# A change to a kernel

A Trainium2 kernel in Tile. Each change is traced through the code before it is run; then its result is given, and at the end why.

## The inputs

The reference program's inputs, by name, type and shape:

~~~text
L0_attn_x: float32 [2, 2048, 256]
L0_attn_means: float32 [8, 256]
L0_attn_prompt_weight: float32 [16, 256]
L0_attn_x_proj_weight: float32 [64, 256]
L0_attn_dt_projs_weight: float32 [256, 32]
L0_attn_dt_projs_bias: float32 [256]
L0_attn_A_logs: float32 [256, 16]
L0_attn_Ds: float32 [256]
L0_ffn_w_gate: float32 [256, 8]
L0_ffn_w1: float32 [8, 256, 512]
L0_ffn_w3: float32 [8, 256, 512]
L0_ffn_w2: float32 [8, 512, 256]
~~~

## The kernel

This version passes the check below.

~~~python
from contextlib import ExitStack
import concourse.bass as bass
import concourse.tile as tile
from concourse import mybir
from concourse._compat import with_exitstack
from concourse.ap import dram_disjoint_views
from concourse.masks import make_identity, make_upper_triangular
F32 = mybir.dt.float32
BF16 = mybir.dt.bfloat16
I32 = mybir.dt.int32
AF = mybir.ActivationFunctionType
ALU = mybir.AluOpType
AX = mybir.AxisListType
PSUM = bass.MemoryType.PSUM
DRAM = bass.MemoryType.DRAM
P = 128
CH = 512
LN_EPS = 1e-5
NORM_EPS_SQ = 1e-24
LOWEST = -3.0e38
LOG1P = (
    1.0, -0.4999989, 0.33329666, -0.24951167, 0.19661018,
    -0.15263274, 0.105329506, -0.056269526, 0.019487686, -0.0031639994,
)
@with_exitstack
def scan_moe_kernel(
    ctx: ExitStack,
    tc: tile.TileContext,
    x: bass.AP,
    means: bass.AP,
    prompt_wT: bass.AP,
    x_proj_wT: bass.AP,
    dt_wT: bass.AP,
    dt_bias: bass.AP,
    a_logs: bass.AP,
    ds_: bass.AP,
    w_gate: bass.AP,
    w_all: bass.AP,
    out: bass.AP,
):
    nc = tc.nc
    B, L, D = x.shape
    K = means.shape[0]
    NS = prompt_wT.shape[1]
    R = dt_wT.shape[0]
    E = w_gate.shape[1]
    H = w_all.shape[2] // (3 * D // P)
    J = L // P
    ND = D // P
    NH = H // P
    NCH = L // CH
    JC = CH // P
    XP = R + 2 * NS
    TS = 256
    TI = TS // P
    NT = (2 * B * L - E) // TS + E
    BJ = B * J
    assert K == E == 8 and R == 32 and L % CH == 0 and H == CH
    NQ = 4
    Q = NS // NQ
    G = P // Q
    assert Q * G == P and G == 32
    cst = ctx.enter_context(tc.tile_pool(name="cst", bufs=1))
    tok = ctx.enter_context(tc.tile_pool(name="tok", bufs=8))
    lst = ctx.enter_context(tc.tile_pool(name="lst", bufs=4))
    sml = ctx.enter_context(tc.tile_pool(name="sml", bufs=1))
    pre = ctx.enter_context(tc.tile_pool(name="pre", bufs=4))
    prep = ctx.enter_context(tc.tile_pool(name="prep", bufs=2))
    scn = ctx.enter_context(tc.tile_pool(name="scn", bufs=2))
    wts = ctx.enter_context(tc.tile_pool(name="wts", bufs=2))
    ffn = ctx.enter_context(tc.tile_pool(name="ffn", bufs=2))
    ps_s = ctx.enter_context(tc.tile_pool(name="ps_s", bufs=1, space=PSUM))
    ps_t = ctx.enter_context(tc.tile_pool(name="ps_t", bufs=2, space=PSUM))
    ps_h = ctx.enter_context(tc.tile_pool(name="ps_h", bufs=1, space=PSUM))
    ps_m = ctx.enter_context(tc.tile_pool(name="ps_m", bufs=2, space=PSUM))
    dram = ctx.enter_context(tc.tile_pool(name="dram", bufs=1, space=DRAM))
    lg_all = cst.tile([P, BJ, E], F32, name="lg_all")
    slot = [cst.tile([P, BJ], I32, name=f"slot{k}") for k in range(2)]
    tile_e = cst.tile([P, NT], I32, name="tile_e")
    line_of = [cst.tile([P, J], I32, name=f"line_of{b}") for b in range(B)]
    token_of = cst.tile([P, NT * TI], I32, name="token_of")
    first = [cst.tile([K, NCH], F32, name=f"first{b}") for b in range(B)]
    last = [cst.tile([K, NCH], F32, name=f"last{b}") for b in range(B)]
    ROWS = B * L + TS
    xn_d = dram.tile([ROWS, D], F32, name="xn")
    share_d = dram.tile([ROWS, 4], F32, name="share")
    acc_d = dram.tile([ROWS, D], F32, name="acc")
    bc_d = [
        [dram.tile([2 * NS, CH], F32, name=f"bc{b}_{c}") for c in range(NCH)] for b in range(B)
    ]
    x_rows = [x[b].rearrange("(p j) d -> p j d", j=J) for b in range(B)]
    def load_x(b: int, j0: int, pool=tok):
        xt = pool.tile([P, JC, D], F32, tag="tok", name="xt")
        nc.sync.dma_start(xt, x_rows[b][:, j0 : j0 + JC, :])
        return xt
    xts = [load_x(b, j0) for b in range(B) for j0 in range(0, J, JC)]
    ident = cst.tile([P, P], F32, name="ident")
    make_identity(nc, ident)
    before = cst.tile([P, P], F32, name="before")
    make_upper_triangular(nc, before, val=1.0, diag=False)
    ones = cst.tile([P, P], F32, name="ones")
    nc.vector.memset(ones, 1.0)
    mask = cst.tile([P, G], F32, name="mask")
    nc.vector.tensor_reduce(mask, ident.rearrange("p (t n) -> p t n", n=Q), AX.X, ALU.add)
    idx_l = cst.tile([P, BJ, K], F32, name="idx_l")
    nc.gpsimd.iota(
        idx_l, pattern=[[0, BJ], [1, K]], base=-K, channel_multiplier=0,
        allow_small_or_imprecise_dtypes=True,
    )
    BK = B * K
    idx_m = cst.tile([P, BK, J], F32, name="idx_m")
    nc.gpsimd.iota(
        idx_m.rearrange("p (b k) j -> p b k j", b=B), pattern=[[0, B], [1, K], [0, J]], base=-K,
        channel_multiplier=0, allow_small_or_imprecise_dtypes=True,
    )
    keep = cst.tile([P, BK, J], F32, name="keep")
    nc.vector.memset(keep, 1.0)
    nc.vector.memset(keep[:, :, 0:1], 0.0)
    keep2 = cst.tile([P, E, BJ], F32, name="keep2")
    nc.vector.memset(keep2, 1.0)
    nc.vector.memset(keep2[:, :, 0:1], 0.0)
    idx_t = cst.tile([P, NT], F32, name="idx_t")
    nc.gpsimd.iota(
        idx_t, pattern=[[1, NT]], base=0, channel_multiplier=0,
        allow_small_or_imprecise_dtypes=True,
    )
    idx_p = cst.tile([P, 2, P], BF16, name="idx_p")
    nc.gpsimd.iota(
        idx_p, pattern=[[0, 2], [1, P]], base=0, channel_multiplier=0,
        allow_small_or_imprecise_dtypes=True,
    )
    token = cst.tile([P, BJ], I32, name="token")
    nc.gpsimd.iota(
        token.rearrange("p (b j) -> p b j", b=B), pattern=[[L, B], [1, J]], base=1,
        channel_multiplier=J,
    )
    parts = cst.tile([P, BJ, 2], F32, name="parts")
    for i, (op, by) in enumerate(((ALU.logical_shift_right, 6), (ALU.bitwise_and, 63))):
        part = cst.tile([P, BJ], I32, name=f"part{i}")
        nc.vector.tensor_scalar(part, token, by, None, op)
        nc.vector.tensor_copy(parts[:, :, i], part)
    spare = cst.tile([P, TI], F32, name="spare")
    nc.gpsimd.iota(
        spare, pattern=[[P, TI]], base=B * L + 1, channel_multiplier=1,
        allow_small_or_imprecise_dtypes=True,
    )
    zero = cst.tile([P, D], F32, name="zero")
    nc.vector.memset(zero, 0.0)
    te8 = cst.tile([P, NT], F32, name="te8")
    at = cst.tile([K, CH], F32, name="at")
    nc.gpsimd.iota(
        at, pattern=[[1, CH]], base=0, channel_multiplier=0, allow_small_or_imprecise_dtypes=True
    )
    begins = cst.tile([K, NCH], F32, name="begins")
    nc.gpsimd.iota(
        begins, pattern=[[-CH, NCH]], base=0, channel_multiplier=0,
        allow_small_or_imprecise_dtypes=True,
    )
    mrow = sml.tile([K, D], F32, tag="mrow", name="mrow")
    nc.sync.dma_start(mrow, means)
    rhs16 = cst.tile([P, ND, G], F32, name="rhs16")
    nc.vector.memset(rhs16, 0.0)
    nc.sync.dma_start(rhs16[:, :, K : K + E], w_gate.rearrange("(h p) e -> p h e", p=P))
    pwT = cst.tile([P, ND, NS], F32, name="pwT")
    nc.sync.dma_start(pwT, prompt_wT.rearrange("(h p) s -> p h s", p=P))
    xpT = cst.tile([P, ND, XP], F32, name="xpT")
    nc.sync.dma_start(xpT, x_proj_wT.rearrange("(h p) c -> p h c", p=P))
    dtT = cst.tile([R, D], F32, name="dtT")
    nc.sync.dma_start(dtT, dt_wT)
    bias = cst.tile([P, ND], F32, name="bias")
    nc.sync.dma_start(bias, dt_bias)
    dcol = cst.tile([P, ND], F32, name="dcol")
    nc.sync.dma_start(dcol, ds_)
    na = cst.tile([P, ND, NS], F32, name="na")
    nc.sync.dma_start(na, a_logs)
    diag = cst.tile([P, ND, P], F32, name="diag")
    for h in range(ND):
        nc.vector.tensor_scalar(diag[:, h, :], ident, dcol[:, h : h + 1], None, ALU.mult)
    nc.sync.dma_start(acc_d[0 : B * L, :], x.rearrange("b l d -> (b l) d"))
    for i in range(TI):
        own = slice(B * L + i * P, B * L + (i + 1) * P)
        nc.sync.dma_start(xn_d[own, :], zero)
        nc.sync.dma_start(acc_d[own, :], zero)
        nc.sync.dma_start(share_d[own, :], zero[:, 0:4])
    def rsqrt(r, v, shape):
        s = sml.tile(shape, F32, tag="rs_s", name="rs_s")
        nc.scalar.activation(s, v, AF.Sqrt)
        nc.vector.reciprocal(r, s)
        t = sml.tile(shape, F32, tag="rs_t", name="rs_t")
        nc.vector.tensor_mul(t, v, r)
        nc.vector.tensor_mul(t, t, r)
        nc.vector.tensor_scalar(t, t, -0.5, 1.5, ALU.mult, ALU.add)
        nc.vector.tensor_mul(r, r, t)
    msq = cst.tile([K, 1], F32, name="msq")
    mjunk = sml.tile([K, D], F32, tag="mn", name="mjunk")
    nc.scalar.activation(mjunk, mrow, AF.Square, accum_out=msq)
    nc.vector.tensor_scalar_max(msq, msq, NORM_EPS_SQ)
    mr = cst.tile([K, 1], F32, name="mr")
    rsqrt(mr, msq, [K, 1])
    mn = sml.tile([K, D], F32, tag="mn", name="mn")
    nc.vector.tensor_scalar(mn, mrow, mr, None, ALU.mult)
    mT = cst.tile([P, ND, K], F32, name="mT")
    for h in range(ND):
        pt = ps_m.tile([P, 2, K], F32, tag="m", name="pt_m")
        nc.tensor.transpose(pt[:, 0, :], mn[:, h * P : (h + 1) * P], ident[:K, :K])
        nc.tensor.transpose(pt[:, 1, :], mrow[:, h * P : (h + 1) * P], ident[:K, :K])
        nc.vector.tensor_copy(rhs16[:, h, 0:K], pt[:, 0, :])
        nc.vector.tensor_copy(mT[:, h, :], pt[:, 1, :])
    cp = cst.tile([K, XP], F32, name="cp")
    nc.vector.memset(cp, 0.0)
    pc = ps_m.tile([K, NS], F32, tag="m", name="pc")
    for h in range(ND):
        nc.tensor.matmul(pc, lhsT=mT[:, h, :], rhs=pwT[:, h, :], start=h == 0, stop=h == ND - 1)
    nc.vector.tensor_copy(cp[:, R + NS :], pc)
    nc.scalar.activation(na, na, AF.Exp)
    nc.vector.tensor_scalar_mul(na, na, -1.0)
    def over(v, last_dim):
        return v.unsqueeze(2).to_broadcast([P, v.shape[1], last_dim])
    def first_of_max(v, tag):
        n = v.shape[1]
        m = sml.tile([P, n], F32, tag=f"m{tag}", name="fm_m")
        nc.vector.tensor_reduce(m, v, AX.X, ALU.max)
        c = sml.tile([P, n, K], F32, tag="fm_c", name="fm_c")
        nc.vector.tensor_tensor(c, v, over(m, K), ALU.is_equal)
        nc.vector.tensor_mul(c, c, idx_l[:, 0:n, :])
        i = sml.tile([P, n], F32, tag=f"i{tag}", name="fm_i")
        nc.vector.tensor_reduce(i, c, AX.X, ALU.min)
        return m, i
    def list_tokens(places, parts, width: int, tag: str):
        pl = ps_m.tile([P, 2, width], F32, tag="m", name="pl")
        cols = []
        for k, place in enumerate(places):
            n = place.shape[1]
            fs = []
            for what, op, by in (("lo", ALU.bitwise_and, P - 1), ("hi", ALU.logical_shift_right, 7)):
                v = sml.tile([P, n], I32, tag=f"{tag}i", name="v")
                nc.vector.tensor_scalar(v, place, by, None, op)
                f = sml.tile([P, n], F32, tag=f"{tag}{what}{k}", name="f")
                nc.vector.tensor_copy(f, v)
                fs.append(f)
            cols += [(fs, i) for i in range(n)]
        for m, ((lo, hi), i) in enumerate(cols):
            one = lst.tile([P, P], BF16, tag="one", name="one")
            nc.vector.tensor_scalar(one, idx_p[:, 0, :], lo[:, i : i + 1], None, ALU.is_equal)
            num = lst.tile([P, 2, width], BF16, tag=f"num{tag}", name="num")
            nc.vector.scalar_tensor_tensor(
                num, idx_p[:, :, 0:width], hi[:, i : i + 1],
                parts[:, i, :].unsqueeze(2).to_broadcast([P, 2, width]), ALU.is_equal, ALU.mult,
            )
            nc.tensor.matmul(
                pl.rearrange("p a q -> p (a q)"), lhsT=one, rhs=num.rearrange("p a q -> p (a q)"),
                start=m == 0, stop=m == len(cols) - 1,
            )
        hi = sml.tile([P, width], F32, tag=f"{tag}h", name="hi")
        nc.vector.tensor_scalar_mul(hi, pl[:, 0, :], 64.0)
        tokens = sml.tile([P, width], F32, tag=f"{tag}t", name="tokens")
        nc.vector.tensor_add(tokens, hi, pl[:, 1, :])
        return tokens
    sc = cst.tile([P, BJ, K], F32, name="sc")
    def normalize(b: int, xts):
        st = sml.tile([P, J, 6], F32, tag="st", name="st")
        for j in range(J):
            nc.vector.bn_stats(st[:, j, :], xts[j // JC][:, j % JC, :])
        nm = sml.tile([P, J], F32, tag="nm", name="nm")
        nc.vector.tensor_add(nm, st[:, :, 1], st[:, :, 4])
        nc.vector.tensor_scalar_mul(nm, nm, -0.5)
        df = sml.tile([P, J], F32, tag="df", name="df")
        nc.vector.tensor_sub(df, st[:, :, 1], st[:, :, 4])
        nc.vector.tensor_mul(df, df, df)
        ve = sml.tile([P, J], F32, tag="ve", name="ve")
        nc.vector.tensor_add(ve, st[:, :, 2], st[:, :, 5])
        nc.vector.scalar_tensor_tensor(df, df, D / 4.0, ve, ALU.mult, ALU.add)
        nc.vector.tensor_scalar(ve, df, 1.0 / D, LN_EPS, ALU.mult, ALU.add)
        rstd = sml.tile([P, J], F32, tag="rstd", name="rstd")
        rsqrt(rstd, ve, [P, J])
        psc = ps_h.tile([P, CH], F32, tag="h1", name="psc")
        for j0 in range(0, J, JC):
            xn = xts[j0 // JC]
            for i in range(JC):
                j = j0 + i
                nc.vector.tensor_scalar(
                    xn[:, i, :], xn[:, i, :], nm[:, j : j + 1], rstd[:, j : j + 1],
                    ALU.add, ALU.mult,
                )
            nc.sync.dma_start(
                xn_d[b * L : (b + 1) * L, :].rearrange("(p j) d -> p j d", j=J)[:, j0 : j0 + JC, :],
                xn,
            )
            xnT = prep.tile([P, ND, CH], F32, tag="dl", name="xnT")
            for h in range(ND):
                pt = ps_m.tile([P, JC, P], F32, tag="m", name="pt_x")
                for i in range(JC):
                    nc.tensor.transpose(pt[:, i, :], xn[:, i, h * P : (h + 1) * P], ident)
                nc.scalar.copy(xnT[:, h, :], pt.rearrange("p i t -> p (i t)"))
            r0 = j0 // JC * G
            for h in range(ND):
                nc.tensor.matmul(
                    psc[r0 : r0 + G, :], lhsT=rhs16[:, h, :], rhs=xnT[:, h, :],
                    start=h == 0, stop=h == ND - 1,
                )
        scT = scn.tile([P, CH], F32, tag="ht", name="scT", bufs=3)
        nc.scalar.copy(scT, psc)
        pb = ps_h.tile([P, JC, JC, G], F32, tag="h3", name="pb")
        for i in range(JC):
            nc.tensor.transpose(
                pb[:, i, :, :].rearrange("p a c -> p (a c)"), scT[:, i * P : (i + 1) * P], ident
            )
        ssq = sml.tile([P, J], F32, tag="ssq", name="ssq")
        nc.vector.tensor_mul(ssq, df, rstd)
        nc.vector.tensor_mul(ssq, ssq, rstd)
        nc.vector.tensor_scalar_max(ssq, ssq, NORM_EPS_SQ)
        rn = sml.tile([P, J], F32, tag="rn", name="rn")
        rsqrt(rn, ssq, [P, J])
        by_token = pb.rearrange("p i a c -> p a i c")
        nc.vector.tensor_tensor(
            sc[:, b * J : (b + 1) * J, :].rearrange("p (a i) k -> p a i k", i=JC),
            by_token[:, :, :, 0:K],
            over(rn, K).rearrange("p (a i) k -> p a i k", i=JC), ALU.mult,
        )
        nc.vector.tensor_copy(
            lg_all[:, b * J : (b + 1) * J, :].rearrange("p (a i) e -> p a i e", i=JC),
            by_token[:, :, :, K : K + E],
        )
    def sort_tokens():
        _, bk = first_of_max(sc, "b")
        oh = sml.tile([P, BK, J], F32, tag="oh1", name="oh")
        nc.vector.tensor_tensor(
            oh.rearrange("p (b k) j -> p b k j", b=B), idx_m.rearrange("p (b k) j -> p b k j", b=B),
            bk.rearrange("p (b j) -> p b j", b=B).unsqueeze(2).to_broadcast([P, B, K, J]),
            ALU.is_equal,
        )
        cum = sml.tile([P, BK, J], F32, tag="cum2", name="cum")
        nc.vector.tensor_tensor_scan(
            cum.rearrange("p k j -> p (k j)"), keep.rearrange("p k j -> p (k j)"),
            oh.rearrange("p k j -> p (k j)"), 0.0, ALU.mult, ALU.add,
        )
        tot = sml.tile([P, BK], F32, tag="tot", name="tot")
        nc.vector.tensor_copy(tot, cum[:, :, J - 1])
        pn = ps_m.tile([P, 2 * BK + B], F32, tag="m", name="pn")
        nc.tensor.matmul(pn[:, 0:BK], lhsT=before, rhs=tot, start=True, stop=True)
        nc.tensor.matmul(pn[:, BK : 2 * BK], lhsT=ones, rhs=tot, start=True, stop=True)
        for b in range(B):
            nc.tensor.matmul(
                pn[0:K, 2 * BK + b : 2 * BK + b + 1], lhsT=tot[:, b * K : (b + 1) * K],
                rhs=ones[:, 0:1], start=True, stop=True,
            )
        cnt = sml.tile([P, BK], F32, tag="cnt", name="cnt")
        nc.vector.tensor_copy(cnt, pn[:, BK : 2 * BK])
        base = sml.tile([P, BK], F32, tag="base", name="base")
        for b in range(B):
            own = slice(b * K, (b + 1) * K)
            nc.vector.tensor_tensor_scan(
                base[:, own], ones[:, 0:K], cnt[:, own], 0.0, ALU.mult, ALU.add
            )
        nc.vector.tensor_sub(base, base, cnt)
        nc.vector.scalar_tensor_tensor(base, base, -1.0, pn[:, 0:BK], ALU.add, ALU.add)
        cntT = sml.tile([K, B], F32, tag="cntT", name="cntT")
        nc.vector.tensor_copy(cntT, pn[0:K, 2 * BK : 2 * BK + B])
        po = ps_m.tile([K, B], F32, tag="m", name="po")
        nc.tensor.matmul(po, lhsT=before[0:K, 0:K], rhs=cntT, start=True, stop=True)
        fst = sml.tile([K, B], F32, tag="fst", name="fst")
        nc.vector.tensor_copy(fst, po)
        nc.vector.tensor_tensor(cum, cum, over(base, J), ALU.add)
        nc.vector.tensor_mul(cum, cum, oh)
        posf = sml.tile([P, BJ], F32, tag="posf", name="posf")
        nc.vector.tensor_reduce(
            posf.rearrange("p (b j) -> p b j", b=B),
            cum.rearrange("p (b k) j -> p b j k", b=B), AX.X, ALU.add,
        )
        pos = sml.tile([P, BJ], I32, tag="pos", name="pos")
        nc.vector.tensor_copy(pos, posf)
        for b in range(B):
            nc.vector.tensor_scalar(first[b], begins, fst[:, b : b + 1], None, ALU.add)
            nc.vector.tensor_scalar(last[b], first[b], cntT[:, b : b + 1], None, ALU.add)
        return pos
    def list_rows(b: int, pos):
        own = slice(b * J, (b + 1) * J)
        tokens = list_tokens([pos[:, own]], parts[:, own, :], J, "s")
        nc.vector.tensor_scalar(line_of[b], tokens, -1.0, None, ALU.add)
    def route():
        lg = lg_all
        m1, i1 = first_of_max(lg, "1")
        oh1 = sml.tile([P, BJ, E], F32, tag="oh1", name="oh1")
        nc.vector.tensor_tensor(oh1, idx_l, over(i1, E), ALU.is_equal)
        nc.vector.scalar_tensor_tensor(lg, oh1, LOWEST, lg, ALU.mult, ALU.add)
        m2, i2 = first_of_max(lg, "2")
        oh2 = sml.tile([P, BJ, E], F32, tag="oh2", name="oh2")
        nc.vector.tensor_tensor(oh2, idx_l, over(i2, E), ALU.is_equal)
        both = sml.tile([P, E, BJ], F32, tag="at", name="both")
        nc.vector.tensor_add(both.rearrange("p e j -> p j e"), oh1, oh2)
        cum = sml.tile([P, E, BJ], F32, tag="cum2", name="cum2")
        nc.vector.tensor_tensor_scan(
            cum.rearrange("p e j -> p (e j)"), keep2.rearrange("p e j -> p (e j)"),
            both.rearrange("p e j -> p (e j)"), 0.0, ALU.mult, ALU.add,
        )
        tot = sml.tile([P, E], F32, tag="tot2", name="tot2")
        nc.vector.tensor_copy(tot, cum[:, :, BJ - 1])
        pn = ps_m.tile([P, 2 * E], F32, tag="m", name="pn2")
        nc.tensor.matmul(pn[:, 0:E], lhsT=before, rhs=tot, start=True, stop=True)
        nc.tensor.matmul(pn[:, E:], lhsT=ones, rhs=tot, start=True, stop=True)
        n_i = sml.tile([P, E], I32, tag="n_i", name="n_i")
        nc.vector.tensor_scalar(n_i, pn[:, E:], float(TS - 1), None, ALU.add)
        nc.vector.tensor_scalar(
            n_i, n_i, TS.bit_length() - 1, None, ALU.logical_shift_right
        )
        nt = sml.tile([P, E], F32, tag="nt", name="nt")
        nc.vector.tensor_copy(nt, n_i)
        end = sml.tile([P, E], F32, tag="end", name="end")
        nc.vector.tensor_tensor_scan(end, ones[:, 0:E], nt, 0.0, ALU.mult, ALU.add)
        base = sml.tile([P, E], F32, tag="base2", name="base2")
        nc.vector.tensor_sub(base, end, nt)
        nc.vector.tensor_scalar(base, base, float(TS), -1.0, ALU.mult, ALU.add)
        nc.vector.tensor_add(base, base, pn[:, 0:E])
        nc.vector.tensor_tensor(cum, cum, over(base, BJ), ALU.add)
        for oh, s in ((oh1, slot[0]), (oh2, slot[1])):
            at = sml.tile([P, BJ, E], F32, tag="at", name="at_slot")
            nc.vector.tensor_mul(at, oh, cum.rearrange("p e j -> p j e"))
            sf = sml.tile([P, BJ], F32, tag="sf", name="sf")
            nc.vector.tensor_reduce(sf, at, AX.X, ALU.add)
            nc.vector.tensor_copy(s, sf)
        tokens = list_tokens(slot, parts, NT * TI, "e")
        none = sml.tile([P, NT, TI], F32, tag="none", name="none")
        nc.vector.tensor_scalar(
            none, tokens.rearrange("p (t i) -> p t i", i=TI), 0.0, None, ALU.is_equal
        )
        nc.vector.tensor_mul(none, none, spare.unsqueeze(1).to_broadcast([P, NT, TI]))
        nc.vector.scalar_tensor_tensor(
            token_of, tokens, -1.0, none.rearrange("p t i -> p (t i)"), ALU.add, ALU.add
        )
        ge = sml.tile([P, NT, E], F32, tag="ge", name="ge")
        nc.vector.tensor_tensor(
            ge, over(idx_t, E), end.unsqueeze(1).to_broadcast([P, NT, E]), ALU.is_ge
        )
        te = sml.tile([P, NT], F32, tag="te", name="te")
        nc.vector.tensor_reduce(te, ge, AX.X, ALU.add)
        nc.vector.tensor_scalar_min(te, te, float(E - 1))
        nc.vector.tensor_copy(tile_e, te)
        nc.vector.tensor_scalar(te8, te, -float(E), None, ALU.add)
        share = sml.tile([P, BJ, 4], F32, tag="share", name="share")
        nc.vector.tensor_copy(share[:, :, 0], i1)
        nc.vector.tensor_copy(share[:, :, 3], i2)
        nc.vector.tensor_sub(m2, m2, m1)
        nc.scalar.activation(m2, m2, AF.Exp)
        nc.vector.tensor_scalar_add(m1, m2, 1.0)
        nc.vector.reciprocal(m1, m1)
        nc.vector.tensor_mul(share[:, :, 1], m2, m1)
        nc.vector.tensor_sub(share[:, :, 2], m1, share[:, :, 1])
        for b in range(B):
            nc.sync.dma_start(
                share_d[b * L : (b + 1) * L, :].rearrange("(p j) c -> p j c", j=J),
                share[:, b * J : (b + 1) * J, :],
            )
    def prepare_scan(b: int, c: int):
        xs = pre.tile([P, JC, D], F32, tag="tok", name="xs")
        for i in range(JC):
            q = c * JC + i
            nc.gpsimd.indirect_dma_start(
                out=xs[:, i, :], out_offset=None, in_=xn_d,
                in_offset=bass.IndirectOffsetOnAxis(ap=line_of[b][:, q : q + 1], axis=0),
            )
        u = pre.tile([P, ND, CH], F32, tag="tok", name="u")
        for h in range(ND):
            pt = ps_m.tile([P, JC, P], F32, tag="m", name="pt_u")
            for i in range(JC):
                nc.tensor.transpose(pt[:, i, :], xs[:, i, h * P : (h + 1) * P], ident)
            nc.scalar.copy(u[:, h, :], pt.rearrange("p i t -> p (i t)"))
        member = scn.tile([K, CH], F32, tag="ht", name="member", bufs=3)
        nc.vector.tensor_scalar(member, at, first[b][:, c : c + 1], None, ALU.is_ge)
        nc.vector.scalar_tensor_tensor(
            member, at, last[b][:, c : c + 1], member, ALU.is_lt, ALU.mult
        )
        px = ps_m.tile([XP, CH], F32, tag="m", name="px")
        for h in range(ND):
            nc.tensor.matmul(px, lhsT=xpT[:, h, :], rhs=u[:, h, :], start=h == 0, stop=False)
        nc.tensor.matmul(px, lhsT=cp, rhs=member, start=False, stop=True)
        xd = prep.tile([XP, CH], F32, tag="xd", name="xd")
        nc.scalar.copy(xd, px)
        nc.sync.dma_start(bc_d[b][c], xd[R:XP, :])
        zs = []
        for q in range(NQ):
            z = scn.tile([P, CH // G, G], F32, tag=f"z{q}", name="z", bufs=1)
            rows = bc_d[b][c][NS + q * Q : NS + (q + 1) * Q, :]
            nc.sync.dma_start(
                z.rearrange("p a t -> p (a t)"),
                rows.unsqueeze(0).to_broadcast([G, Q, CH]),
            )
            nc.vector.tensor_mul(z, z, mask.unsqueeze(1).to_broadcast([P, CH // G, G]))
            zs.append(z)
        dl = prep.tile([P, ND, CH], F32, tag="dl", name="dl")
        e = pre.tile([P, ND, CH], F32, tag="tok", name="e")
        r = pre.tile([P, ND, CH], F32, tag="tok", name="r")
        for h in range(ND):
            pd = ps_m.tile([P, CH], F32, tag="m", name="pd")
            nc.tensor.matmul(
                pd, lhsT=dtT[:, h * P : (h + 1) * P], rhs=xd[0:R, :], start=True, stop=True
            )
            nc.scalar.activation(e[:, h, :], pd, AF.Abs, bias=bias[:, h : h + 1])
            nc.scalar.activation(r[:, h, :], pd, AF.Relu, bias=bias[:, h : h + 1])
        nc.scalar.activation(e, e, AF.Exp, scale=-1.0)
        nc.vector.tensor_scalar(dl, e, LOG1P[-1], None, ALU.mult)
        for k in LOG1P[-2::-1]:
            nc.vector.scalar_tensor_tensor(dl, dl, k, e, ALU.add, ALU.mult)
        nc.vector.tensor_add(dl, dl, r)
        du = prep.tile([P, ND, CH], F32, tag="du", name="du")
        nc.vector.tensor_mul(du, dl, u)
        return u, zs, dl, du
    carry = cst.tile([P, NQ, ND, Q], F32, name="carry")
    def begin_piece(b: int, c: int, u):
        ys = []
        for h in range(ND):
            y = ps_s.tile([P, JC, P], F32, tag=f"y{h}", name=f"y{h}")
            for i in range(JC):
                nc.tensor.matmul(
                    y[:, i, :], lhsT=u[:, h, i * P : (i + 1) * P], rhs=diag[:, h, :],
                    start=i == 0, stop=False, skip_group_check=True,
                )
            ys.append(y)
        return ys
    def load_b(b: int, c: int, q: int):
        bt = scn.tile([P, Q, CH], F32, tag="b", name="bt")
        nc.sync.dma_start(bt, bc_d[b][c][q * Q : (q + 1) * Q, :].partition_broadcast(P))
        return bt
    def scan_states(b: int, c: int, q: int, h: int, ys, zs, dl, du, bt):
        hs = scn.tile([P, CH, Q], F32, tag="hs", name="hs")
        for i in range(Q):
            n = q * Q + i
            da = scn.tile([P, CH], F32, tag="da", name="da", bufs=4)
            nc.scalar.activation(da, dl[:, h, :], AF.Exp, scale=na[:, h, n : n + 1])
            bu = scn.tile([P, CH], F32, tag="bu", name="bu", bufs=4)
            nc.vector.tensor_mul(bu, du[:, h, :], bt[:, i, :])
            start = carry[:, q, h, i : i + 1] if c else 0.0
            nc.vector.tensor_tensor_scan(hs[:, :, i], da, bu, start, ALU.mult, ALU.add)
        if c < NCH - 1:
            nc.scalar.copy(carry[:, q, h, :], hs[:, CH - 1, :])
        for i in range(JC):
            pt = ps_t.tile([P, P // G, P], F32, tag="t", name="pt_s")
            for j in range(P // G):
                t0 = i * P + j * G
                nc.tensor.transpose(
                    pt[:, j, :], hs[:, t0 : t0 + G, :].rearrange("p t n -> p (t n)"), ident
                )
            ht = scn.tile([P, P // G, P], F32, tag="ht", name="ht", bufs=3)
            nc.scalar.copy(ht, pt)
            for j in range(P // G):
                nc.tensor.matmul(
                    ys[h][j * G : (j + 1) * G, i, :], lhsT=zs[q][:, i * (P // G) + j, :],
                    rhs=ht[:, j, :], start=False, stop=q == NQ - 1, skip_group_check=True,
                )
    out_rows = out.rearrange("b l d -> (b l) d")
    after = mybir.DependencyInfo(mybir.DependencyClass.Sync, mybir.DependencyReason.DATA)
    adding = []
    def wait_for_adds(ins):
        for other in adding:
            tc.add_manual_dep(ins, other.name, after, reason="rows added")
    def add_rows(to, parts):
        now = []
        for numbers, rows in parts:
            ins = nc.gpsimd.indirect_dma_start(
                out=to, out_offset=bass.IndirectOffsetOnAxis(ap=numbers, axis=0),
                in_=rows, in_offset=None, compute_op=ALU.add,
            ).ins
            for other in now:
                tc.declare_no_dep(ins, other, reason="different rows")
            wait_for_adds(ins)
            now.append(ins)
        adding[:] = now
    def finish_scan(b: int, c: int, ys):
        yt = tok.tile([P, JC, D], F32, tag="tok", name="yt")
        for h in range(ND):
            nc.scalar.copy(yt[:, :, h * P : (h + 1) * P], ys[h])
        add_rows(
            out_rows if (b, c) == (B - 1, NCH - 1) else acc_d,
            [(line_of[b][:, c * JC + i : c * JC + i + 1], yt[:, i, :]) for i in range(JC)],
        )
    def load_tile(t: int):
        e = nc.sync.value_load(tile_e[0:1, t : t + 1], min_val=0, max_val=E - 1)
        w = wts.tile([P, 3 * ND * H], F32, tag="w", name="w_sb")
        nc.sync.dma_start(w, w_all[bass.ds(e, 1), :, :].rearrange("e p c -> p (e c)"))
        xg = ffn.tile([P, TI, D], F32, tag="xg", name="xg_sb")
        for i in range(TI):
            q = t * TI + i
            nc.gpsimd.indirect_dma_start(
                out=xg[:, i, :], out_offset=None, in_=xn_d,
                in_offset=bass.IndirectOffsetOnAxis(ap=token_of[:, q : q + 1], axis=0),
            )
        sh = ffn.tile([P, TI, 4], F32, tag="sh", name="sh", bufs=3)
        for i in range(TI):
            q = t * TI + i
            nc.gpsimd.indirect_dma_start(
                out=sh[:, i, :], out_offset=None, in_=share_d,
                in_offset=bass.IndirectOffsetOnAxis(ap=token_of[:, q : q + 1], axis=0),
            )
        own = ffn.tile([P, TI], F32, tag="own", name="own", bufs=3)
        nc.vector.scalar_tensor_tensor(
            own, sh[:, :, 0], te8[:, t : t + 1], sh[:, :, 2], ALU.is_equal, ALU.mult
        )
        nc.vector.tensor_add(own, own, sh[:, :, 1])
        return w, xg, own
    def tile_up(w, xg, own):
        pt = ps_m.tile([P, ND, TI, P], F32, tag="m", name="pt_g")
        for h in range(ND):
            for i in range(TI):
                nc.tensor.transpose(pt[:, h, i, :], xg[:, i, h * P : (h + 1) * P], ident)
        xT = ffn.tile([P, ND, TS], F32, tag="xT", name="xT")
        nc.scalar.copy(xT, pt.rearrange("p h i t -> p h (i t)"))
        w1, w3 = (
            w[:, k * ND * H : (k + 1) * ND * H].rearrange("p (h f) -> p h f", h=ND)
            for k in range(2)
        )
        g = ffn.tile([P, NH, TS], F32, tag="g", name="g")
        for f0 in range(0, NH, 2):
            p1 = ps_h.tile([P, 2, TS], F32, tag="h1", name="p1_ps")
            p3 = ps_h.tile([P, 2, TS], F32, tag="h3", name="p3_ps")
            for wk, p in ((w1, p1), (w3, p3)):
                for f in range(2):
                    for h in range(ND):
                        nc.tensor.matmul(
                            p[:, f, :], lhsT=wk[:, h, (f0 + f) * P : (f0 + f + 1) * P],
                            rhs=xT[:, h, :], start=h == 0, stop=h == ND - 1,
                        )
            t = ffn.tile([P, 2, TS], F32, tag="t", name="t_sb")
            nc.scalar.activation(t, p1, AF.Tanh, scale=0.5)
            nc.vector.scalar_tensor_tensor(t, t, 1.0, p1, ALU.add, ALU.mult)
            nc.vector.scalar_tensor_tensor(g[:, f0 : f0 + 2, :], t, 0.5, p3, ALU.mult, ALU.mult)
        return g
    def tile_down(t: int, w, own, g):
        w2 = w[:, 2 * ND * H :].rearrange("p (f d) -> p f d", f=NH)
        py = ps_m.tile([P, TI, D], F32, tag="m", name="py")
        for i in range(TI):
            for f in range(NH):
                nc.tensor.matmul(
                    py[:, i, :], lhsT=g[:, f, i * P : (i + 1) * P], rhs=w2[:, f, :],
                    start=f == 0, stop=f == NH - 1,
                )
        yo = tok.tile([P, TI, D], F32, tag="tok", name="yo")
        for i in range(TI):
            nc.scalar.activation(yo[:, i, :], py[:, i, :], AF.Copy, scale=own[:, i : i + 1])
        add_rows(
            acc_d,
            [(token_of[:, t * TI + i : t * TI + i + 1], yo[:, i, :]) for i in range(TI)],
        )
    pending = []
    def unit(t: int):
        if t < NT:
            g = tile_up(*loaded[t])
        if pending:
            p, gp = pending.pop()
            tile_down(p, loaded[p][0], loaded[p][2], gp)
            if p + 2 < NT:
                loaded.append(load_tile(p + 2))
        if t < NT:
            pending.append((t, g))
    pieces = [(b, c) for b in range(B) for c in range(NCH)]
    n_step = len(pieces) * NQ * ND
    last_slot, step, done = n_step - 6, 0, 0
    def experts_beside():
        nonlocal done
        while done <= NT and done * last_slot < step * (NT + 1):
            unit(done)
            done += 1
        if done == NT + 1:
            done += 1
            for r0 in range(0, B * L, L):
                wait_for_adds(
                    nc.sync.dma_start(out_rows[r0 : r0 + L, :], acc_d[r0 : r0 + L, :]).ins
                )
    for b in range(B):
        normalize(b, xts[b * NCH : (b + 1) * NCH])
    pos = sort_tokens()
    list_rows(0, pos)
    route()
    list_rows(1, pos)
    ready = prepare_scan(*pieces[0])
    loaded = [load_tile(0), load_tile(1)]
    for k, (b, c) in enumerate(pieces):
        u, zs, dl, du = ready
        ys = begin_piece(b, c, u)
        for q in range(NQ):
            bt = load_b(b, c, q)
            for h in range(ND):
                scan_states(b, c, q, h, ys, zs, dl, du, bt)
                step += 1
                experts_beside()
            if q == NQ // 2 and k + 1 < len(pieces):
                ready = prepare_scan(*pieces[k + 1])
        finish_scan(b, c, ys)
def kernel(
    L0_attn_x, L0_attn_means, L0_attn_prompt_weight, L0_attn_x_proj_weight,
    L0_attn_dt_projs_weight, L0_attn_dt_projs_bias, L0_attn_A_logs, L0_attn_Ds,
    L0_ffn_w_gate, L0_ffn_w1, L0_ffn_w3, L0_ffn_w2,
):
    import numpy as np
    import concourse.bacc as bacc
    from concourse.bass_utils import run_bass_kernel_spmd
    def columns(v):
        v = np.asarray(v)
        return v.reshape(-1, P, *v.shape[1:]).swapaxes(0, 1)
    def rows(w):
        w = np.asarray(w)
        return w.reshape(w.shape[0], -1, P, w.shape[2]).swapaxes(1, 2).reshape(w.shape[0], P, -1)
    ins = {
        "x": L0_attn_x,
        "means": L0_attn_means,
        "prompt_wT": np.asarray(L0_attn_prompt_weight).T,
        "x_proj_wT": np.asarray(L0_attn_x_proj_weight).T,
        "dt_wT": np.asarray(L0_attn_dt_projs_weight).T,
        "dt_bias": columns(L0_attn_dt_projs_bias),
        "a_logs": columns(L0_attn_A_logs),
        "ds": columns(L0_attn_Ds),
        "w_gate": L0_ffn_w_gate,
        "w_all": np.concatenate([rows(L0_ffn_w1), rows(L0_ffn_w3), rows(L0_ffn_w2)], axis=2),
    }
    ins = {f"in_{k}_dram": np.ascontiguousarray(v) for k, v in ins.items()}
    nc = bacc.Bacc("TRN2", target_bir_lowering=False, num_devices=1)
    args = [
        nc.dram_tensor(k, v.shape, mybir.dt.from_np(v.dtype), kind="ExternalInput").ap()
        for k, v in ins.items()
    ]
    shape = ins["in_x_dram"].shape
    args.append(nc.dram_tensor("out_0_dram", shape, F32, kind="ExternalOutput").ap())
    with tile.TileContext(nc) as tc:
        scan_moe_kernel(tc, *args)
    r = run_bass_kernel_spmd(nc, [ins], core_ids=[0])
    return r.results[0]["out_0_dram"]
~~~

## The check

Each version is built for the chip and then run in the instruction-level simulator with its race detector on. The run must end, and the outputs must be finite and agree with the reference within bounds. A version can fail by a data race, a semaphore race, a deadlock, NaN or inf, wrong values, a read of memory that it has not written, or a refusal by the build. The simulator fills memory that was never written with NaN and refuses most reads of bytes that still belong to an earlier tile. Tile gives a tile its slot at its first write; tiles of one tag take their slots in the order in which the code first writes them, while other ready work may be reordered; a deadlock over slots is found when the kernel is built. The race detector takes semaphore waits and drains, with what follows from them, as order. Queue order serves between TensorE's matmuls and transposes, except in the row-tile case below; on another engine it does not order a compute instruction's write after an earlier compute instruction's read, whatever the distance. It also counts as data races, when nothing orders them, two engines on one PSUM bank and 32-partition quadrant, reads included; two matmuls from different row tiles of one tiling mode into one bank and quadrant; and two Pool instructions in which different Q7 cores both read or both write the same 16 partitions, the cores being counted from each operand's start partition. A wait on an engine's compute instruction covers its earlier compute instructions. Most reads of SBUF or PSUM bytes last written under another tensor's name are refused, padding included.

## Change 1, to the kernel above

~~~diff
--- before.py
+++ after.py
@@ -51,9 +51,9 @@
     NCH = L // CH
     JC = CH // P
     XP = R + 2 * NS
-    TS = 256
-    TI = TS // P
+    TS = P
     NT = (2 * B * L - E) // TS + E
+    SH = 4
     BJ = B * J
     assert K == E == 8 and R == 32 and L % CH == 0 and H == CH
     NQ = 4
@@ -67,7 +67,6 @@
     pre = ctx.enter_context(tc.tile_pool(name="pre", bufs=4))
     prep = ctx.enter_context(tc.tile_pool(name="prep", bufs=2))
     scn = ctx.enter_context(tc.tile_pool(name="scn", bufs=2))
-    wts = ctx.enter_context(tc.tile_pool(name="wts", bufs=2))
     ffn = ctx.enter_context(tc.tile_pool(name="ffn", bufs=2))
     ps_s = ctx.enter_context(tc.tile_pool(name="ps_s", bufs=1, space=PSUM))
     ps_t = ctx.enter_context(tc.tile_pool(name="ps_t", bufs=2, space=PSUM))
@@ -76,22 +75,22 @@
     dram = ctx.enter_context(tc.tile_pool(name="dram", bufs=1, space=DRAM))
     lg_all = cst.tile([P, BJ, E], F32, name="lg_all")
     slot = [cst.tile([P, BJ], I32, name=f"slot{k}") for k in range(2)]
-    tile_e = cst.tile([P, NT], I32, name="tile_e")
+    w_row = cst.tile([P, NT], I32, name="w_row")
     line_of = [cst.tile([P, J], I32, name=f"line_of{b}") for b in range(B)]
-    token_of = cst.tile([P, NT * TI], I32, name="token_of")
+    token_of = cst.tile([P, NT], I32, name="token_of")
     first = [cst.tile([K, NCH], F32, name=f"first{b}") for b in range(B)]
     last = [cst.tile([K, NCH], F32, name=f"last{b}") for b in range(B)]
     ROWS = B * L + TS
-    xn_d = dram.tile([ROWS, D], F32, name="xn")
-    share_d = dram.tile([ROWS, 4], F32, name="share")
+    xn_d = dram.tile([ROWS, D + SH], F32, name="xn")
     acc_d = dram.tile([ROWS, D], F32, name="acc")
     bc_d = [
         [dram.tile([2 * NS, CH], F32, name=f"bc{b}_{c}") for c in range(NCH)] for b in range(B)
     ]
     x_rows = [x[b].rearrange("(p j) d -> p j d", j=J) for b in range(B)]
     def load_x(b: int, j0: int, pool=tok):
-        xt = pool.tile([P, JC, D], F32, tag="tok", name="xt")
-        nc.sync.dma_start(xt, x_rows[b][:, j0 : j0 + JC, :])
+        xt = pool.tile([P, JC, D + SH], F32, tag="tok", name="xt")
+        nc.gpsimd.memset(xt[:, :, D:], 0.0)
+        nc.sync.dma_start(xt[:, :, 0:D], x_rows[b][:, j0 : j0 + JC, :])
         return xt
     xts = [load_x(b, j0) for b in range(B) for j0 in range(0, J, JC)]
     ident = cst.tile([P, P], F32, name="ident")
@@ -139,14 +138,19 @@
         part = cst.tile([P, BJ], I32, name=f"part{i}")
         nc.vector.tensor_scalar(part, token, by, None, op)
         nc.vector.tensor_copy(parts[:, :, i], part)
-    spare = cst.tile([P, TI], F32, name="spare")
-    nc.gpsimd.iota(
-        spare, pattern=[[P, TI]], base=B * L + 1, channel_multiplier=1,
+    spare = cst.tile([P, 1], F32, name="spare")
+    nc.gpsimd.iota(
+        spare, pattern=[[0, 1]], base=B * L + 1, channel_multiplier=1,
         allow_small_or_imprecise_dtypes=True,
     )
-    zero = cst.tile([P, D], F32, name="zero")
+    zero = cst.tile([P, D + SH], F32, name="zero")
     nc.vector.memset(zero, 0.0)
     te8 = cst.tile([P, NT], F32, name="te8")
+    row_p = cst.tile([P, 1], F32, name="row_p")
+    nc.gpsimd.iota(
+        row_p, pattern=[[0, 1]], base=0, channel_multiplier=1, allow_small_or_imprecise_dtypes=True
+    )
+    w_sb = [cst.tile([P, 3 * ND * H], F32, name=f"w{i}") for i in range(2)]
     at = cst.tile([K, CH], F32, name="at")
     nc.gpsimd.iota(
         at, pattern=[[1, CH]], base=0, channel_multiplier=0, allow_small_or_imprecise_dtypes=True
@@ -177,11 +181,8 @@
     for h in range(ND):
         nc.vector.tensor_scalar(diag[:, h, :], ident, dcol[:, h : h + 1], None, ALU.mult)
     nc.sync.dma_start(acc_d[0 : B * L, :], x.rearrange("b l d -> (b l) d"))
-    for i in range(TI):
-        own = slice(B * L + i * P, B * L + (i + 1) * P)
-        nc.sync.dma_start(xn_d[own, :], zero)
-        nc.sync.dma_start(acc_d[own, :], zero)
-        nc.sync.dma_start(share_d[own, :], zero[:, 0:4])
+    nc.sync.dma_start(xn_d[B * L :, :], zero)
+    nc.sync.dma_start(acc_d[B * L :, :], zero[:, 0:D])
     def rsqrt(r, v, shape):
         s = sml.tile(shape, F32, tag="rs_s", name="rs_s")
         nc.scalar.activation(s, v, AF.Sqrt)
@@ -260,7 +261,7 @@
     def normalize(b: int, xts):
         st = sml.tile([P, J, 6], F32, tag="st", name="st")
         for j in range(J):
-            nc.vector.bn_stats(st[:, j, :], xts[j // JC][:, j % JC, :])
+            nc.vector.bn_stats(st[:, j, :], xts[j // JC][:, j % JC, 0:D])
         nm = sml.tile([P, J], F32, tag="nm", name="nm")
         nc.vector.tensor_add(nm, st[:, :, 1], st[:, :, 4])
         nc.vector.tensor_scalar_mul(nm, nm, -0.5)
@@ -273,13 +274,13 @@
         nc.vector.tensor_scalar(ve, df, 1.0 / D, LN_EPS, ALU.mult, ALU.add)
         rstd = sml.tile([P, J], F32, tag="rstd", name="rstd")
         rsqrt(rstd, ve, [P, J])
-        psc = ps_h.tile([P, CH], F32, tag="h1", name="psc")
+        psc = ps_h.tile([P, CH], F32, tag="h0", name="psc")
         for j0 in range(0, J, JC):
             xn = xts[j0 // JC]
             for i in range(JC):
                 j = j0 + i
                 nc.vector.tensor_scalar(
-                    xn[:, i, :], xn[:, i, :], nm[:, j : j + 1], rstd[:, j : j + 1],
+                    xn[:, i, 0:D], xn[:, i, 0:D], nm[:, j : j + 1], rstd[:, j : j + 1],
                     ALU.add, ALU.mult,
                 )
             nc.sync.dma_start(
@@ -300,7 +301,7 @@
                 )
         scT = scn.tile([P, CH], F32, tag="ht", name="scT", bufs=3)
         nc.scalar.copy(scT, psc)
-        pb = ps_h.tile([P, JC, JC, G], F32, tag="h3", name="pb")
+        pb = ps_h.tile([P, JC, JC, G], F32, tag="h1", name="pb")
         for i in range(JC):
             nc.tensor.transpose(
                 pb[:, i, :, :].rearrange("p a c -> p (a c)"), scT[:, i * P : (i + 1) * P], ident
@@ -418,15 +419,10 @@
             sf = sml.tile([P, BJ], F32, tag="sf", name="sf")
             nc.vector.tensor_reduce(sf, at, AX.X, ALU.add)
             nc.vector.tensor_copy(s, sf)
-        tokens = list_tokens(slot, parts, NT * TI, "e")
-        none = sml.tile([P, NT, TI], F32, tag="none", name="none")
-        nc.vector.tensor_scalar(
-            none, tokens.rearrange("p (t i) -> p t i", i=TI), 0.0, None, ALU.is_equal
-        )
-        nc.vector.tensor_mul(none, none, spare.unsqueeze(1).to_broadcast([P, NT, TI]))
-        nc.vector.scalar_tensor_tensor(
-            token_of, tokens, -1.0, none.rearrange("p t i -> p (t i)"), ALU.add, ALU.add
-        )
+        tokens = list_tokens(slot, parts, NT, "e")
+        none = sml.tile([P, NT], F32, tag="none", name="none")
+        nc.vector.tensor_scalar(none, tokens, 0.0, spare, ALU.is_equal, ALU.mult)
+        nc.vector.scalar_tensor_tensor(token_of, tokens, -1.0, none, ALU.add, ALU.add)
         ge = sml.tile([P, NT, E], F32, tag="ge", name="ge")
         nc.vector.tensor_tensor(
             ge, over(idx_t, E), end.unsqueeze(1).to_broadcast([P, NT, E]), ALU.is_ge
@@ -434,9 +430,13 @@
         te = sml.tile([P, NT], F32, tag="te", name="te")
         nc.vector.tensor_reduce(te, ge, AX.X, ALU.add)
         nc.vector.tensor_scalar_min(te, te, float(E - 1))
-        nc.vector.tensor_copy(tile_e, te)
         nc.vector.tensor_scalar(te8, te, -float(E), None, ALU.add)
-        share = sml.tile([P, BJ, 4], F32, tag="share", name="share")
+        held = sml.tile([P, NT], F32, tag="held", name="held")
+        nc.vector.memset(held[:, 0:2], 0.0)
+        nc.vector.tensor_tensor(held[:, 2:], te[:, 2:], te[:, : NT - 2], ALU.is_equal)
+        nc.vector.tensor_scalar(held, held, float(E * P), row_p, ALU.mult, ALU.add)
+        nc.vector.scalar_tensor_tensor(w_row, te, float(P), held, ALU.mult, ALU.add)
+        share = sml.tile([P, BJ, SH], F32, tag="share", name="share")
         nc.vector.tensor_copy(share[:, :, 0], i1)
         nc.vector.tensor_copy(share[:, :, 3], i2)
         nc.vector.tensor_sub(m2, m2, m1)
@@ -447,17 +447,19 @@
         nc.vector.tensor_sub(share[:, :, 2], m1, share[:, :, 1])
         for b in range(B):
             nc.sync.dma_start(
-                share_d[b * L : (b + 1) * L, :].rearrange("(p j) c -> p j c", j=J),
+                xn_d[b * L : (b + 1) * L, D:].rearrange("(p j) c -> p j c", j=J),
                 share[:, b * J : (b + 1) * J, :],
             )
-    def prepare_scan(b: int, c: int):
-        xs = pre.tile([P, JC, D], F32, tag="tok", name="xs")
+    def gather_scan(b: int, c: int):
+        xs = pre.tile([P, JC, D + SH], F32, tag="tok", name="xs")
         for i in range(JC):
             q = c * JC + i
             nc.gpsimd.indirect_dma_start(
                 out=xs[:, i, :], out_offset=None, in_=xn_d,
                 in_offset=bass.IndirectOffsetOnAxis(ap=line_of[b][:, q : q + 1], axis=0),
             )
+        return xs
+    def prepare_scan(b: int, c: int, xs):
         u = pre.tile([P, ND, CH], F32, tag="tok", name="u")
         for h in range(ND):
             pt = ps_m.tile([P, JC, P], F32, tag="m", name="pt_u")
@@ -572,84 +574,72 @@
             out_rows if (b, c) == (B - 1, NCH - 1) else acc_d,
             [(line_of[b][:, c * JC + i : c * JC + i + 1], yt[:, i, :]) for i in range(JC)],
         )
-    def load_tile(t: int):
-        e = nc.sync.value_load(tile_e[0:1, t : t + 1], min_val=0, max_val=E - 1)
-        w = wts.tile([P, 3 * ND * H], F32, tag="w", name="w_sb")
-        nc.sync.dma_start(w, w_all[bass.ds(e, 1), :, :].rearrange("e p c -> p (e c)"))
-        xg = ffn.tile([P, TI, D], F32, tag="xg", name="xg_sb")
-        for i in range(TI):
-            q = t * TI + i
-            nc.gpsimd.indirect_dma_start(
-                out=xg[:, i, :], out_offset=None, in_=xn_d,
-                in_offset=bass.IndirectOffsetOnAxis(ap=token_of[:, q : q + 1], axis=0),
-            )
-        sh = ffn.tile([P, TI, 4], F32, tag="sh", name="sh", bufs=3)
-        for i in range(TI):
-            q = t * TI + i
-            nc.gpsimd.indirect_dma_start(
-                out=sh[:, i, :], out_offset=None, in_=share_d,
-                in_offset=bass.IndirectOffsetOnAxis(ap=token_of[:, q : q + 1], axis=0),
-            )
-        own = ffn.tile([P, TI], F32, tag="own", name="own", bufs=3)
+    w_rows = w_all.rearrange("e p c -> (e p) c")
+    def load_weights(t: int):
+        nc.gpsimd.indirect_dma_start(
+            out=w_sb[t % 2], out_offset=None, in_=w_rows,
+            in_offset=bass.IndirectOffsetOnAxis(ap=w_row[:, t : t + 1], axis=0),
+            bounds_check=E * P - 1, oob_is_err=False,
+        )
+    def load_rows(t: int):
+        xg = ffn.tile([P, D + SH], F32, tag="xg", name="xg_sb", bufs=4)
+        nc.gpsimd.indirect_dma_start(
+            out=xg, out_offset=None, in_=xn_d,
+            in_offset=bass.IndirectOffsetOnAxis(ap=token_of[:, t : t + 1], axis=0),
+        )
+        own = ffn.tile([P, 1], F32, tag="own", name="own", bufs=6)
         nc.vector.scalar_tensor_tensor(
-            own, sh[:, :, 0], te8[:, t : t + 1], sh[:, :, 2], ALU.is_equal, ALU.mult
-        )
-        nc.vector.tensor_add(own, own, sh[:, :, 1])
-        return w, xg, own
-    def tile_up(w, xg, own):
-        pt = ps_m.tile([P, ND, TI, P], F32, tag="m", name="pt_g")
+            own, xg[:, D : D + 1], te8[:, t : t + 1], xg[:, D + 2 : D + 3], ALU.is_equal, ALU.mult
+        )
+        nc.vector.tensor_add(own, own, xg[:, D + 1 : D + 2])
+        return xg, own
+    def tile_up(t: int, xg):
+        pt = ps_m.tile([P, ND, P], F32, tag="m", name="pt_g")
         for h in range(ND):
-            for i in range(TI):
-                nc.tensor.transpose(pt[:, h, i, :], xg[:, i, h * P : (h + 1) * P], ident)
+            nc.tensor.transpose(pt[:, h, :], xg[:, h * P : (h + 1) * P], ident)
         xT = ffn.tile([P, ND, TS], F32, tag="xT", name="xT")
-        nc.scalar.copy(xT, pt.rearrange("p h i t -> p h (i t)"))
-        w1, w3 = (
-            w[:, k * ND * H : (k + 1) * ND * H].rearrange("p (h f) -> p h f", h=ND)
-            for k in range(2)
-        )
+        nc.scalar.copy(xT, pt)
+        ps = []
+        for i in range(2):
+            wk = w_sb[t % 2][:, i * ND * H : (i + 1) * ND * H].rearrange("p (h f) -> p h f", h=ND)
+            p = ps_h.tile([P, NH, TS], F32, tag=f"h{i}", name=f"p{i}_ps")
+            for f in range(NH):
+                for h in range(ND):
+                    nc.tensor.matmul(
+                        p[:, f, :], lhsT=wk[:, h, f * P : (f + 1) * P], rhs=xT[:, h, :],
+                        start=h == 0, stop=h == ND - 1,
+                    )
+            ps.append(p)
+        s = ffn.tile([P, NH, TS], F32, tag="t", name="t_sb")
+        nc.scalar.activation(s, ps[0], AF.Tanh, scale=0.5)
+        nc.vector.scalar_tensor_tensor(s, s, 1.0, ps[0], ALU.add, ALU.mult)
         g = ffn.tile([P, NH, TS], F32, tag="g", name="g")
-        for f0 in range(0, NH, 2):
-            p1 = ps_h.tile([P, 2, TS], F32, tag="h1", name="p1_ps")
-            p3 = ps_h.tile([P, 2, TS], F32, tag="h3", name="p3_ps")
-            for wk, p in ((w1, p1), (w3, p3)):
-                for f in range(2):
-                    for h in range(ND):
-                        nc.tensor.matmul(
-                            p[:, f, :], lhsT=wk[:, h, (f0 + f) * P : (f0 + f + 1) * P],
-                            rhs=xT[:, h, :], start=h == 0, stop=h == ND - 1,
-                        )
-            t = ffn.tile([P, 2, TS], F32, tag="t", name="t_sb")
-            nc.scalar.activation(t, p1, AF.Tanh, scale=0.5)
-            nc.vector.scalar_tensor_tensor(t, t, 1.0, p1, ALU.add, ALU.mult)
-            nc.vector.scalar_tensor_tensor(g[:, f0 : f0 + 2, :], t, 0.5, p3, ALU.mult, ALU.mult)
+        nc.vector.scalar_tensor_tensor(g, s, 0.5, ps[1], ALU.mult, ALU.mult)
         return g
-    def tile_down(t: int, w, own, g):
-        w2 = w[:, 2 * ND * H :].rearrange("p (f d) -> p f d", f=NH)
-        py = ps_m.tile([P, TI, D], F32, tag="m", name="py")
-        for i in range(TI):
-            for f in range(NH):
-                nc.tensor.matmul(
-                    py[:, i, :], lhsT=g[:, f, i * P : (i + 1) * P], rhs=w2[:, f, :],
-                    start=f == 0, stop=f == NH - 1,
-                )
-        yo = tok.tile([P, TI, D], F32, tag="tok", name="yo")
-        for i in range(TI):
-            nc.scalar.activation(yo[:, i, :], py[:, i, :], AF.Copy, scale=own[:, i : i + 1])
-        add_rows(
-            acc_d,
-            [(token_of[:, t * TI + i : t * TI + i + 1], yo[:, i, :]) for i in range(TI)],
-        )
+    def tile_down(t: int, own, g):
+        w2 = w_sb[t % 2][:, 2 * ND * H :].rearrange("p (f d) -> p f d", f=NH)
+        py = ps_m.tile([P, D], F32, tag="m", name="py")
+        for f in range(NH):
+            nc.tensor.matmul(
+                py, lhsT=g[:, f, :], rhs=w2[:, f, :], start=f == 0, stop=f == NH - 1
+            )
+        yo = ffn.tile([P, D], F32, tag="yo", name="yo", bufs=3)
+        nc.scalar.activation(yo, py, AF.Copy, scale=own)
+        add_rows(acc_d, [(token_of[:, t : t + 1], yo)])
     pending = []
     def unit(t: int):
         if t < NT:
-            g = tile_up(*loaded[t])
+            xg, own = loaded[t]
+            g = tile_up(t, xg)
+            if t + 3 < NT:
+                loaded.append(load_rows(t + 3))
         if pending:
-            p, gp = pending.pop()
-            tile_down(p, loaded[p][0], loaded[p][2], gp)
+            p, own_p, gp = pending.pop()
+            tile_down(p, own_p, gp)
             if p + 2 < NT:
-                loaded.append(load_tile(p + 2))
+                load_weights(p + 2)
         if t < NT:
-            pending.append((t, g))
+            pending.append((t, own, g))
     pieces = [(b, c) for b in range(B) for c in range(NCH)]
     n_step = len(pieces) * NQ * ND
     last_slot, step, done = n_step - 6, 0, 0
@@ -668,10 +658,15 @@
         normalize(b, xts[b * NCH : (b + 1) * NCH])
     pos = sort_tokens()
     list_rows(0, pos)
+    xs = gather_scan(*pieces[0])
     route()
     list_rows(1, pos)
-    ready = prepare_scan(*pieces[0])
-    loaded = [load_tile(0), load_tile(1)]
+    ready = prepare_scan(*pieces[0], xs)
+    loaded = []
+    for t in range(2):
+        loaded.append(load_rows(t))
+        load_weights(t)
+    loaded.append(load_rows(2))
     for k, (b, c) in enumerate(pieces):
         u, zs, dl, du = ready
         ys = begin_piece(b, c, u)
@@ -682,7 +677,7 @@
                 step += 1
                 experts_beside()
             if q == NQ // 2 and k + 1 < len(pieces):
-                ready = prepare_scan(*pieces[k + 1])
+                ready = prepare_scan(*pieces[k + 1], gather_scan(*pieces[k + 1]))
         finish_scan(b, c, ys)
 def kernel(
     L0_attn_x, L0_attn_means, L0_attn_prompt_weight, L0_attn_x_proj_weight,
~~~

### Trace

1. The hunks, in order.
   - `TS = P`, `TI` gone, `SH = 4`. This resizes `NT` and everything of width `NT`.
   - Pool `wts` is removed. `w_row` replaces `tile_e`, and `token_of` becomes `[P, NT]`.
   - `xn_d` becomes `[ROWS, D + SH]`, and `share_d` goes.
   - `load_x` makes `xt` D+SH wide, with a Pool memset of the last four columns.
   - `spare`, `zero`, `row_p` and the fixed pair `w_sb` are set up. One zeroing DMA each goes to `xn_d` and `acc_d`.
   - `normalize` works on `0:D`, and the PSUM tags become `h0` and `h1`.
   - `route` gets a new `none`, `held`, `w_row` and a share DMA into `xn_d[..., D:]`.
   - `gather_scan` is split from `prepare_scan`, and piece 0 is gathered before `route`.
   - `load_weights`, `load_rows`, `tile_up`, `tile_down`, `unit` and the prologue are rewritten.

2. Sizes. `psc[r0 : r0 + G]` with G = 32 fills four bands of 128 partitions, so NCH = 4 and L = 2048. `xts` has B·NCH tiles, all live, in 8 `tok` slots, which fits B = 2. The old `[P, ND, TI, P]` in one bank fits ND = 2, D = 256. H = 512 and NH = 4.
   - NT was 8184 // 256 + 8 = 39 and is now 8184 // 128 + 8 = 63 + 8 = 71.
   - The worst sum of ceil(n_e/128) for 8192 pairs is floor((8192 + 8·127)/128) = 71. The bound holds.

3. Token list. Do the slots still fit the one-hot scheme? The largest slot is 71·128 − 1 = 9087, and its high part, `>> 7`, is 70. `idx_p[:, :, 0:width]` with width 71 stays inside 128. `pl` is 2·71 = 142 fp32, inside a bank. The count shift is `TS.bit_length() - 1` = 7, which matches 128. Bases use `float(TS)`. The column is the tile number and the row is the place in it, so `token_of[:, t]` is right.

4. Empty places. `tensor_scalar(none, tokens, 0.0, spare, is_equal, mult)` gives 4097 + p where the token is 0, and −1 is added: 4096 + p. ROWS = 4096 + 128, so the maximum 4223 is in range. Both zeroing DMAs cover rows 4096..4223, with shapes [128, 260] and [128, 256]. An fp32 `[P, 1]` scalar beside an immediate is legal on VectorE: the Trainium skill's Vector engine page gives a scalar operand as an immediate or a `[P, 1]` operand.

5. `xn_d` columns 256..259. Who writes them before the first read? The memset `xt[:, :, D:]` and the DMA into `xt[:, :, 0:D]` fill disjoint columns. `normalize` rescales only `0:D` and sends the full 260 columns. `list_rows(0, pos)` follows both `normalize` calls, so `gather_scan` for piece 0 finds rows 0..4095 written. Those four columns are 0 there, and `prepare_scan` transposes only `h * P : (h + 1) * P`, up to 256.

6. Does the share DMA race with that gather? The gather names `in_=xn_d` whole and the share DMA writes `xn_d[b * L : (b + 1) * L, D:]`, an overlap in one tile. It is a write after read, and after the write from `normalize`, on a tracked DRAM tile, so Tile places the waits. The share DMA waits for the gather, and the gather waits only for `line_of[0]`: no cycle. `load_rows` comes later and reads after the share writes.

7. Slot sharing in `tok` and `pre`. `yt` is [P, 4, 256] in a slot of 4·260 floats. It is written wholly by two copies and read by `yt[:, i, :]`, so no padding is read. In `pre` the order stays xs, u, e, r per piece; piece 0's `xs` is merely earlier and no other `pre` tile is written in `route`.

8. Weight rows. te is 0..7, `held` = (te[t] == te[t−2])·1024 + p, and `w_row` = te·128 + held. For t = 0, 1 the memset gives 0, so the index is te·128 + p ≤ 1023. A repeated expert gives at least 1024, above `bounds_check=E * P - 1`, and with `oob_is_err=False` the row is skipped.
   - Is the kept buffer right? Tile t uses `w_sb[t % 2]`, last filled or kept for t−2. If experts match, its contents match by induction from t = 0, 1, which always load. Values up to 2047 are exact in fp32.
   - `w_rows` merges e and p of a contiguous input. Row te·128 + p holds 3072 floats, the width of `w_sb`.

9. Order of loads and uses.
   - unit(0): tile_up(0), load_rows(3), nothing pending.
   - unit(1): tile_up(1), load_rows(4), tile_down(0), load_weights(2) into `w_sb[0]`, after both readers of tile 0.
   - unit(35): tile_up(35), load_rows(38), tile_down(34), load_weights(36) into `w_sb[0]`.
   - unit(70): tile_up(70), tile_down(69); 71 < 71 fails, so no load. unit(71): tile_down(70).
   
   `loaded` starts with 0, 1, 2 and gains t + 3, so `loaded[t]` exists. Overwriting `w_sb` is a tracked write after read of a named tile.

10. Could slots lock? `xg`: tiles t..t+3 need at most 4, and t is already used when t+3 is written. `own`: t−1..t+3 are 5, bufs is 6. `g`: g(t) beside g(t−1), 2 slots. `xT` and `t` die within a unit, and `yo` has 3. In code order each new tile's predecessor has all its readers already issued, so no cycle forms.

11. PSUM. Tags y0, y1, two t, h0, h1, two m make 8 banks. `p` is [P, 4, 128] fp32 = 2 KiB, one bank. Each f opens with `start` at h = 0 after the earlier f has closed. The Trainium skill's PSUM page says that `first_mm` clears the bits, not the data, so finished columns survive. `py` is one closed group of 256 columns. ScalarE's tanh and VectorE's read of `ps[0]` are ordered through `s`; `ps[1]` is read by VectorE alone. Each VectorE instruction has one PSUM tensor.

12. Share formula. `xg` columns D, D+1, D+2 are i1, the lesser share and the difference, as `sh` was. Spare rows have 0 against te8 in −8..−1, so `own` = 0 and a zero row is added. Numbers within one tile are unique, since a token enters an expert once and the spares differ by p; the repeated-index warning does not bite.

13. Adds. Each add waits for all in `adding`, then replaces it. n_step = 64 and last_slot = 58. Done = 71 needs 71·58 = 4118 < 72·step, thus step 58 (4176). Piece 6 finishes after step 56, so the copy of `acc_d` to `out` follows its adds, and the last piece adds to `out_rows` afterwards with `adding` and the tracked output as order.

14. Space. Is the total pushed up?
   - `tok` +512, `pre` +256, `xg` +128, `own` +96, `sh` −96, `xT` −2048, `g` −4096, `yo` +3072: −2176.
   - Constants, with `w_row`, `te8` and `idx_t` +128 each: about +416.
   - `ge` +1024, `te` +128, `held` +288, lists about −224: +1216.
   
   `w_sb` equals the old `wts`, 24 KiB. The net is about −544 bytes, so it fits.

15. Weighing. No fault was found. The riskiest new access is the skipped reload of `w_sb[t % 2]`, closed by `te[:, 2:], te[:, : NT - 2], ALU.is_equal` together with `bounds_check=E * P - 1, oob_is_err=False`. Next is the share DMA into the table already being gathered, closed by both naming `xn_d`. The remaining doubt is how the builder treats the bounds option and a whole tile given as `scale=own`. The forecast is a pass.

Verdict before the run: it passes the check (chance of passing: 87 in 100).

### Result

The version passed the check. It also gave the right result on a Trainium2 chip.

## Why change 1 passed

A near version produced NaN or inf:

~~~text
NonfiniteError: xn_104 has 512 nan elements, 1.5384615384615385% of the runs that the gather moves
~~~

From that version to this one:

~~~diff
--- before.py
+++ after.py
@@ -89,6 +89,7 @@
     x_rows = [x[b].rearrange("(p j) d -> p j d", j=J) for b in range(B)]
     def load_x(b: int, j0: int, pool=tok):
-        xt = pool.tile([P, JC, D], F32, tag="tok", name="xt")
-        nc.sync.dma_start(xt, x_rows[b][:, j0 : j0 + JC, :])
+        xt = pool.tile([P, JC, D + SH], F32, tag="tok", name="xt")
+        nc.gpsimd.memset(xt[:, :, D:], 0.0)
+        nc.sync.dma_start(xt[:, :, 0:D], x_rows[b][:, j0 : j0 + JC, :])
         return xt
     xts = [load_x(b, j0) for b in range(B) for j0 in range(0, J, JC)]
@@ -261,5 +262,5 @@
         st = sml.tile([P, J, 6], F32, tag="st", name="st")
         for j in range(J):
-            nc.vector.bn_stats(st[:, j, :], xts[j // JC][:, j % JC, :])
+            nc.vector.bn_stats(st[:, j, :], xts[j // JC][:, j % JC, 0:D])
         nm = sml.tile([P, J], F32, tag="nm", name="nm")
         nc.vector.tensor_add(nm, st[:, :, 1], st[:, :, 4])
@@ -280,9 +281,9 @@
                 j = j0 + i
                 nc.vector.tensor_scalar(
-                    xn[:, i, :], xn[:, i, :], nm[:, j : j + 1], rstd[:, j : j + 1],
+                    xn[:, i, 0:D], xn[:, i, 0:D], nm[:, j : j + 1], rstd[:, j : j + 1],
                     ALU.add, ALU.mult,
                 )
             nc.sync.dma_start(
-                xn_d[b * L : (b + 1) * L, 0:D].rearrange("(p j) d -> p j d", j=J)[:, j0 : j0 + JC, :],
+                xn_d[b * L : (b + 1) * L, :].rearrange("(p j) d -> p j d", j=J)[:, j0 : j0 + JC, :],
                 xn,
             )
~~~

The riskiest access is the first gather of piece 0. `xs = gather_scan(*pieces[0])` now stands before `route()`, and `in_=xn_d` moves whole rows of D + SH = 260 floats, while the share values reach columns 256 to 259 only at the end of `route()`. The passing version has those bytes written earlier: `nc.gpsimd.memset(xt[:, :, D:], 0.0)` zeroes them in SBUF, `normalize` rescales only `0:D`, and the DMA to `xn_d[b * L : (b + 1) * L, :]` carries the full row.

The near version loaded `[P, JC, D]` and wrote only `xn_d[b * L : (b + 1) * L, 0:D]`. Its message fits one gather of 128 rows: 128 · 4 = 512 NaN elements, and 512 / (128 · 260) = 1.538 %. The message names the table, not the gather; an `indirect_dma_start` of piece 0 is likely, since it is the one issued before the share DMA. `prepare_scan` transposes only columns below 256, so the NaN would not have reached the arithmetic there. The deciding rule comes from the stated check and the message: never-written memory holds NaN, and everything a gather moves is examined, used or not. The later share write is a write after read on the tracked `xn_d`, which Tile orders.

The trace in hindsight. The forecast was right. Step 5 decided it: it asked who writes columns 256 to 259 before the first read and closed on the memset and the full-row DMA, exactly what the near version lacked. Step 6 is false in "the gather waits only for `line_of[0]`": the gather also needs the rows of `xn_d` written by `normalize` and the zeroing DMA. No cycle follows from that either. The recounts hold: NT 71, index at most 2047, step 58 for the last unit, net −544 bytes. Step 15 left the bounds option and `scale=own` open; the pass and the chip run settle that both build and give right values. Step 15 ranked the reload of `w_sb[t % 2]` and the share DMA as the riskiest accesses and left out the early whole-row gather, which is the one that failed in the near version.

To carry over. When a table's rows are widened with columns filled later, and a whole-row gather is moved ahead of that fill, check that every column the gather moves has been written by then, including columns its consumer never uses.
